# Convolution epilogue reworked: ScalarE unscales in PSUM, VectorE merges by predicate, and the residual is folded into the skip term

A Trainium2 kernel in raw Bass, reviewed for correctness before it was run.

## The reference

~~~python
import numpy as np
import jax
import jax.numpy as jnp
def _softmax(x, axis=-1):
    return jax.nn.softmax(x, axis=axis)
def _gelu(x):
    return jax.nn.gelu(x, approximate=True)
def _silu(x):
    return jax.nn.silu(x)
def _sigmoid(x):
    return jax.nn.sigmoid(x)
def _layernorm(x, axis=-1, eps=1e-05):
    m = jnp.mean(x, axis=axis, keepdims=True)
    v = jnp.var(x, axis=axis, keepdims=True)
    return (x - m) / jnp.sqrt(v + eps)
def _scatter_add(tgt, idx, src, axis=0):
    return tgt.at[idx].add(src)
def _segment_sum(src, seg, n):
    return jax.ops.segment_sum(src, seg, n)
kernel_name = 'mk_cond_resid_d2_seqx_r4_3362b5'
def setup_inputs(seed: int=0):
    np.random.seed(seed)
    _w = jnp.asarray
    def _rec_inputs():
        import jax
        import jax.numpy as jnp
        _rk = jax.random.key(seed)
        x = -0.0003929 + 0.9999 * jax.random.normal(jax.random.fold_in(_rk, 1), (32, 64, 1024), jnp.float32)
        _lenS = 64 - jax.random.randint(jax.random.fold_in(_rk, 7), (32,), 0, max(1, 64 // 4) + 1, jnp.int32)
        _lenS2 = 64 - jax.random.randint(jax.random.fold_in(_rk, 8), (32,), 0, max(1, 64 // 4) + 1, jnp.int32)
        itok_B_8_3872 = jax.random.randint(jax.random.fold_in(_rk, 11), (32,), 8, 3873, jnp.int32)
        itok_B_3_7 = jax.random.randint(jax.random.fold_in(_rk, 12), (32,), 3, 8, jnp.int32)
        return (x, itok_B_8_3872, itok_B_3_7)
    x, itok_B_8_3872, itok_B_3_7 = _rec_inputs()
    def _L0_cond_setup():
        import math
        import jax, jax.numpy as jnp
        import numpy as np
        H, N, B, L = (64, 64, 16, 1024)
        DT_MIN, DT_MAX = (0.001, 0.1)
        def _get_kernel(log_dt, C, log_A_real, A_imag, length):
            Cc = C[..., 0] + 1j * C[..., 1]
            dt = jnp.exp(log_dt)
            A = -jnp.exp(log_A_real) + 1j * A_imag
            dtA = A * dt[:, None]
            P = dtA[:, :, None] * jnp.arange(length, dtype=jnp.float32)
            Cs = Cc * (jnp.exp(dtA) - 1.0) / A
            K = 2.0 * jnp.einsum('hn,hnl->hl', Cs, jnp.exp(P)).real
            return K
        key = jax.random.key(seed)
        ks = jax.random.split(key, 6)
        u = jax.random.normal(ks[0], (B, H, L), dtype=jnp.float32)
        length = jax.random.randint(ks[1], (B,), 0, L)
        log_dt = jax.random.uniform(ks[2], (H,), dtype=jnp.float32) * (math.log(DT_MAX) - math.log(DT_MIN)) + math.log(DT_MIN)
        C = jax.random.normal(ks[3], (H, N, 2), dtype=jnp.float32)
        log_A_real = jnp.log(0.5 * jnp.ones((H, N), dtype=jnp.float32))
        A_imag = math.pi * jnp.broadcast_to(jnp.arange(N, dtype=jnp.float32), (H, N))
        D = jax.random.normal(ks[4], (H,), dtype=jnp.float32)
        return {'u': u, 'length': length, 'log_dt': log_dt, 'C': C, 'log_A_real': log_A_real, 'A_imag': A_imag, 'D': D}
    _L0_cond_all = _L0_cond_setup()
    _L0_cond_in = {k: v for k, v in _L0_cond_all.items() if k in ('log_dt', 'C', 'log_A_real', 'A_imag', 'D')}
    del _L0_cond_all
    def _L1_cond_setup():
        import jax, jax.numpy as jnp
        import numpy as np
        MAX_LORAS, OUT, IN = (8, 1024, 1024)
        B, S = (4, 512)
        key = jax.random.key(seed)
        k1, k2, k3 = jax.random.split(key, 3)
        x = jax.random.normal(k1, (B, S, IN), dtype=jnp.float32)
        weight = jax.random.normal(k2, (MAX_LORAS, OUT, IN), dtype=jnp.float32) * 0.02
        adapter_ids = jax.random.randint(k3, (B,), 0, MAX_LORAS, dtype=jnp.int32)
        return {'x': x, 'weight': weight, 'adapter_ids': adapter_ids}
    _L1_cond_all = _L1_cond_setup()
    _L1_cond_in = {k: v for k, v in _L1_cond_all.items() if k in ('weight',)}
    del _L1_cond_all
    return {'x': x, 'itok_B_8_3872': itok_B_8_3872, 'itok_B_3_7': itok_B_3_7, 'L0_cond_log_dt': _L0_cond_in['log_dt'], 'L0_cond_C': _L0_cond_in['C'], 'L0_cond_log_A_real': _L0_cond_in['log_A_real'], 'L0_cond_A_imag': _L0_cond_in['A_imag'], 'L0_cond_D': _L0_cond_in['D'], 'L1_cond_weight': _L1_cond_in['weight']}
def reference(x, itok_B_8_3872, itok_B_3_7, L0_cond_log_dt, L0_cond_C, L0_cond_log_A_real, L0_cond_A_imag, L0_cond_D, L1_cond_weight):
    import jax
    import jax.numpy as jnp
    def _L0_cond_ref(u, length, log_dt, C, log_A_real, A_imag, D):
        import math
        import jax, jax.numpy as jnp
        import numpy as np
        H, N, B, L = (64, 64, 16, 1024)
        DT_MIN, DT_MAX = (0.001, 0.1)
        def _get_kernel(log_dt, C, log_A_real, A_imag, length):
            Cc = C[..., 0] + 1j * C[..., 1]
            dt = jnp.exp(log_dt)
            A = -jnp.exp(log_A_real) + 1j * A_imag
            dtA = A * dt[:, None]
            P = dtA[:, :, None] * jnp.arange(length, dtype=jnp.float32)
            Cs = Cc * (jnp.exp(dtA) - 1.0) / A
            K = 2.0 * jnp.einsum('hn,hnl->hl', Cs, jnp.exp(P)).real
            return K
        Bq, Hq, Lq = u.shape
        mask = (jnp.arange(Lq) < length[:, None]).astype(u.dtype)
        u_m = u * mask[:, None, :]
        kernel = _get_kernel(log_dt, C, log_A_real, A_imag, Lq)
        n = 2 * Lq
        k_f = jnp.fft.rfft(kernel, n=n)
        u_f = jnp.fft.rfft(u_m, n=n)
        y = jnp.fft.irfft(u_f * k_f, n=n)[..., :Lq]
        y = y + u_m * D[:, None]
        return y * mask[:, None, :]
    def _L1_cond_ref(x, weight, adapter_ids):
        import jax, jax.numpy as jnp
        import numpy as np
        MAX_LORAS, OUT, IN = (8, 1024, 1024)
        B, S = (4, 512)
        w = weight[adapter_ids]
        return jnp.einsum('bsi,boi->bso', x, w)
    x = x + _L0_cond_ref(x, itok_B_8_3872, L0_cond_log_dt, L0_cond_C, L0_cond_log_A_real, L0_cond_A_imag, L0_cond_D)
    x = x + _L1_cond_ref(x, L1_cond_weight, itok_B_3_7)
    return x
_drawn_inputs = setup_inputs
def setup_inputs(seed=0):
    import zlib
    import numpy as np
    out = dict(_drawn_inputs(seed))
    spreads = {'L0_cond_log_A_real': (-0.6931471824645996, 0.2)}
    factors = {}
    for name, (base, spread) in spreads.items():
        noise = np.random.default_rng([zlib.crc32(name.encode()), seed]).standard_normal(out[name].shape)
        drawn = base * np.exp(spread * noise) if base else spread * noise
        out[name] = jnp.asarray(drawn.astype(out[name].dtype))
    for name, factor in factors.items():
        out[name] = (out[name] * factor).astype(out[name].dtype)
    return out
~~~

## The kernel before

This version passed the check below.

Parts that the change does not touch are left out, as marked.

~~~python
import math
from contextlib import ExitStack
import concourse.bass as bass
from concourse import mybir
class Chain:
    def __init__(self, engine, semaphore):
        self.engine, self.semaphore, self.base, self.n = engine, semaphore, 0, 0
    def turn(self, base):
        self.base, self.n = base, 0
    def mark(self, instruction):
        self.n += 1
        instruction.then_inc(self.semaphore, 1)
    def link(self, instruction):
        self.mark(instruction)
        self.engine.wait_ge(self.semaphore, self.base + self.n)
def ssm_conv_then_adapter_kernel(nc, x_in, control_in, params_in, w_in, out):
    f32, f32r, f16, i32 = mybir.dt.float32, mybir.dt.float32r, mybir.dt.float16, mybir.dt.int32
    ALU = mybir.AluOpType
    ACT = mybir.ActivationFunctionType
    AX = mybir.AxisListType.X
    P = 128
    B, H, L = out.shape
    N = P // 2
    NA = w_in.shape[0]
    NB = L // P
    COL = NB * B
    GH = 8
    NG = H // GH
    NPAIR = GH // 2
    S = 32
    KROW = L + P
    COPIES = 32
    RUN = P // COPIES
    Q = 4
    CQ = NB // Q
    SLOTS = (B + NA) // 2
    SURE = B // 2
    POS = 2 * (SLOTS + 1)
    FIELDS = 8
    F_B0, F_B1, F_FIRST, F_ADAPTER, F_TWO, F_ACTIVE, F_NUMBER, F_ODD = range(FIELDS)
    EARLY_QUARTERS = (2, 5)
    WARM_START, WARM_MIDDLE = 26, 12
    PEEL = 4
    HALF = L // 2
    SCALED = 3
    INV_2PI = 1.0 / (2.0 * math.pi)
    TWO_PI_HI = 6.28125
    TWO_PI_LO = 2.0 * math.pi - TWO_PI_HI
    PI_BELOW = 3.141592
# ... lines 50 to 53 left out
    with ctx:
        def sem(name):
            return ctx.enter_context(nc.semaphore(name))
        def tile(where, name, shape, dt=f32):
            return where.enter_context(nc.sbuf_tensor(name, shape, dt))
# ... lines 59 to 77 left out
        w_lo = tile(ctx, "w_lo", [P, NB, L], f32r)
        with ExitStack() as early:
            mag = tile(early, "mag", [P, 2, H, S])
            phase = tile(early, "phase", [P, 2, GH, S])
            turns = tile(early, "turns", [P, 2, GH, S], i32)
            sine = tile(early, "sine", [P, 2, GH, S])
            factor = tile(early, "factor", [P, 2, GH, S])
            swapped = tile(early, "swapped", [P, GH, S])
            left = tile(early, "left", [P, GH, S])
            k_tile = tile(early, "k_tile", [S, GH, S, 2], f16)
            ctl = tile(early, "ctl", [P, 1024])
        w_raw = tile(ctx, "w_raw", [P, NB, L])
        def raw(s, q):
            if isinstance(s, int) and s == 0 and q < 2:
                return w_raw_early[:, CQ * (1 - q):CQ * (2 - q), :]
            return w_raw[:, CQ * q:CQ * (q + 1), :]
        with ExitStack() as early:
            strips = tile(early, "strips", [P, NPAIR, 2, L])
            mid = tile(early, "mid", [P, 2, 2, COL])
            small = tile(early, "small", [P, 38 * H])
        strips16 = strips[:, :, :, :].bitcast(f16).rearrange("p k e (d m two) -> p k e two d m", two=2, d=NB)
        z_hi = tile(ctx, "z_hi", [P, 2, NB, P], f32r)
        z_lo = tile(ctx, "z_lo", [P, 2, NB, P], f32r)
        o_tile = tile(ctx, "o_tile", [P, 2, L])
        taken = [0]
# ... lines 103 to 110 left out
        c_re, c_im = c_ri[:, 0:H], c_ri[:, H:2 * H]
        d_row = params[:, 5 * H:6 * H]
        kint, scale2 = (scratch[:, 2 * i * H:2 * (i + 1) * H].bitcast(i32) for i in (0, 1))
        rest, expm, expd = (scratch[:, 2 * i * H:2 * (i + 1) * H] for i in (2, 3, 4))
        scale2f = scale2.bitcast(f32)
# ... lines 116 to 172 left out
        banks = [ctx.enter_context(nc.psum_tensor(f"bank{i}", [P, 512], f32)) for i in range(8)]
# ... lines 174 to 178 left out
        k_row = nc.dram_tensor("k_row", [H, KROW], f32, kind="Internal")
        k_rows = k_row[:, P:KROW].rearrange("(g h) (a b) -> g a h b", g=NG, a=S)
        k_dram = nc.dram_tensor("k_padded", [H, COPIES, KROW], f32, kind="Internal")
# ... lines 182 to 204 left out
        scale_step = sem("scale_step")
        x_scale_ready, x_hi_ready, x_lo_ready = sem("x_scale_ready"), sem("x_hi_ready"), sem("x_lo_ready")
        k_made, k_scaled_ready = sem("k_made"), sem("k_scaled_ready")
        k_hi_ready, k_out = sem("k_hi_ready"), sem("k_out")
        k_stored, k_copied = sem("k_stored"), sem("k_copied")
        zeros_ready, zeros_stored = sem("zeros_ready"), sem("zeros_stored")
        strip_in = [[sem(f"strip_in{k}_{e}") for e in range(2)] for k in range(NPAIR)]
        conv_done = sem("conv_done")
        masked = sem("masked")
        added, added_last = sem("added"), sem("added_last")
        early_hi_ready, early_lo_ready = sem("early_hi_ready"), sem("early_lo_ready")
        raw_in = [sem(f"raw_in{q}") for q in range(Q)]
        diag_ready = sem("diag_ready")
        w_hi_ready, w_lo_ready = sem("w_hi_ready"), sem("w_lo_ready")
        w_used = sem("w_used")
        z_hi_ready, z_lo_ready = sem("z_hi_ready"), sem("z_lo_ready")
# ... lines 221 to 223 left out
        NCONST = 17
        block = ctx.enter_context(nc.Block())
        def field(engine, s, f, top):
            return engine.value_load(table[0:1, bass.ds(s * FIELDS + f, 1)], min_val=0, max_val=top)
        def slot_loop(engine, body):
            for s in range(1, PEEL):
                body(s, s % 2, s // 2)
            with engine.Fori(PEEL // 2, SURE // 2) as t:
                for par in range(2):
                    body(2 * t + par, par, t)
# ... lines 234 to 247 left out
        def _(sp):
# ... lines 249 to 262 left out
            def load_strips(g, k):
                if g > 0:
                    sp.wait_ge(conv_done, (g - 1) * NPAIR + k + 1)
                for e in range(2):
                    sp.dma_start(strips[:, k, e, :], strip_source(g * GH + 2 * k + e)).then_inc(strip_in[k][e], 16)
# ... lines 268 to 325 left out
        def _(pool):
# ... lines 327 to 354 left out
            constant.link(nc.gpsimd.memset(values[:, 0:1], 1.0))
            pool.wait_ge(params_loaded, 16)
            chain.link(nc.gpsimd.memset(skip_row[:, :], 0.0))
            pool.wait_ge(coef_ready, 2)
            base = chain.n
            PER = 2
            def left_factor(g):
                chain.turn(base + PER * g)
                pool.wait_ge(factor_ready, g + 1)
                if not (isinstance(g, int) and g == 0):
                    pool.wait_ge(k_made, g)
                nc.gpsimd.tensor_copy(skip_row[0:1, :], d_row[0:1, bass.ds(g * GH, GH)]).then_inc(skip_ready, 1)
                chain.link(nc.gpsimd.tensor_tensor(left[:, :, :], factor[:, 0, :, :],
                                                   alpha[:, bass.ds(g * GH, GH)].unsqueeze(2).to_broadcast([P, GH, S]),
                                                   ALU.mult))
                pool.wait_ge(swap_ready, 2 * (g + 1))
                chain.link(nc.gpsimd.tensor_tensor(swapped[:, :, :], swapped[:, :, :],
                                                   beta[:, bass.ds(g * GH, GH)].unsqueeze(2).to_broadcast([P, GH, S]),
                                                   ALU.mult))
                nc.gpsimd.tensor_tensor(left[:, :, :], left[:, :, :], swapped[:, :, :], ALU.add).then_inc(left_ready, 1)
            def add_masked(g, pairs=range(NPAIR)):
                pool.wait_ge(x_loaded, g + 1)
                for k in pairs:
                    n = g * NPAIR + k
                    pool.wait_ge(masked, 2 * (n + 1))
                    nc.gpsimd.tensor_tensor(z_pair[:, bass.ds(n, 1)].rearrange("p o e n -> p (o e n)"),
                                            z_pair[:, bass.ds(n, 1)].rearrange("p o e n -> p (o e n)"),
                                            mid[:, k % 2, :, :].rearrange("p e n -> p (e n)"), ALU.add).then_inc(added, 1)
            left_factor(0)
            left_factor(1)
            left_factor(2)
            add_masked(0, [0, 1, 2])
            with pool.Fori(1, NG - 2) as g:
                left_factor(g + 2)
                add_masked(g - 1, [3])
                add_masked(g, [0, 1, 2])
            add_masked(NG - 3, [3])
            def add_identity(s, quarters=range(Q)):
                for q in quarters:
                    pool.wait_ge(raw_in[q], 16 * (s + 1))
                    for c in range(CQ * q, CQ * (q + 1)):
                        diagonal = raw(s, q)[:, c - CQ * q, c * P:(c + 1) * P]
                        nc.gpsimd.tensor_tensor(diagonal, diagonal,
                                                ident[:, :], ALU.add).then_inc(diag_ready, 1)
            add_masked(NG - 2, [0])
            add_identity(0, [0, 1])
            add_masked(NG - 2, [1, 2, 3])
            add_masked(NG - 1, [0, 1, 2])
            add_identity(0, [2, 3])
            def slot(s):
                first = field(pool, s, F_FIRST, 1)
                with pool.If(first == 1):
                    add_identity(s)
                with pool.Else():
                    pool.wait_ge(diag_ready, NB * s)
                    pool.sem_inc(diag_ready, NB)
            pool.wait_ge(table_ready, 1)
            with pool.Fori(1, SLOTS) as s:
                slot(s)
        @block.scalar
        def _(act):
            def scaled_magnitudes(g):
                for h in range(g * GH, (g + 1) * GH):
                    last = nc.scalar.activation(mag[:, :, h, :], power.rearrange("p (e s) -> p e s", e=2), ACT.Exp,
                                                scale=dre[:, h:h + 1])
                last.then_inc(mag_ready, 1)
            def rest_of_magnitudes():
# ... lines 422 to 447 left out
            def store_k(g):
                act.wait_ge(k_out, g + 1)
                act.dma_start(k_rows[bass.ds(g, 1)].rearrange("o a h b -> (o a) h b"),
                              k_tile[:, :, :, :].rearrange("a h b two -> a h (b two)").bitcast(f32)
                              ).then_inc(k_stored, 16)
            def sum_x(g):
                act.wait_ge(x_loaded, g + 1)
                if not (isinstance(g, int) and g == 0):
                    act.wait_ge(x_bound_summed, g)
                for k in range(NPAIR):
                    nc.scalar.activation(magnitude[:, k, :], z_pair[:, bass.ds(g * NPAIR + k, 1)].rearrange("p o e n -> p (o e n)"),
                                         ACT.Abs, accum_out=x_sums[:, k:k + 1]).then_inc(x_sums_ready, 1)
            def x_high(g):
                act.wait_ge(x_scale_ready, g + 1)
                if not (isinstance(g, int) and g < 2):
                    act.wait_ge(conv_done, (g - 1) * NPAIR)
                nc.scalar.activation(x16[:, bass.ds(g % 2, 1), 0, :].rearrange("p o n -> p (o n)"),
                                     z_group[:, bass.ds(g, 1), :].rearrange("p o n -> p (o n)"), ACT.Copy,
                                     scale=x_scale[:, bass.ds(g, 1)]).then_inc(x_hi_ready, 1)
            sines(0)
            act.wait_ge(zeros_ready, 1)
            act.dma_start(k_row[:, 0:P], mid[0:H, 0, 0, 0:P]
                          ).then_inc(zeros_stored, 16)
            scaled_magnitudes(1)
            sum_x(0)
            exchange(0)
            scaled_magnitudes(2)
            k_high(0)
# ... lines 476 to 480 left out
            k_high(1)
            store_k(1)
            rest_of_magnitudes()
            sines(2)
            exchange(2)
            x_high(1)
            sum_x(2)
            sines(3)
            k_high(2)
            store_k(2)
            exchange(3)
            x_high(2)
            sum_x(3)
            k_high(3)
            store_k(3)
            with act.Fori(4, NG) as g:
                sines(g)
                x_high(g - 1)
                exchange(g)
                sum_x(g)
                k_high(g)
                store_k(g)
            x_high(NG - 1)
            def split_high(s, quarters=range(Q)):
                for q in quarters:
                    act.wait_ge(diag_ready, NB * s + CQ * (q + 1))
                    if not (isinstance(s, int) and s == 0):
                        act.wait_ge(w_used, Q * (s - 1) + q + 1)
                    elif q >= 2:
                        act.wait_ge(w_lo_ready, Q - q)
# ... lines 511 to 513 left out
            def high_parts(b, par, channels, done):
                for j in range(2):
                    nc.scalar.copy(z_hi[:, par, :, j * H + channels.start:j * H + channels.stop],
                                   z_hcb[:, :, channels, bass.ds(b[j], 1)].rearrange("p c h o -> p c (h o)")
                                   ).then_inc(done, 1)
            def gather_high(s, par):
                b = [field(act, s, f, B - 1) for f in (F_B0, F_B1)]
                if not (isinstance(s, int) and s < 2):
                    act.wait_ge(w_used, Q * (s - 1))
                high_parts(b, par, slice(0, H), z_hi_ready)
            def finish(s, par, t):
                act.wait_ge(w_used, Q * (s + 1))
                if not (isinstance(t, int) and t == 0):
                    act.wait_ge(stored[par], 32 * t)
                nc.scalar.copy(o_tile[:, par, 0:HALF], slot_ps[par][0][:, :]).then_inc(out_act, 1)
            def slot(s, par, t):
                gather_high(s, par)
                first = field(act, s, F_FIRST, 1)
                with act.If(first == 1):
                    split_high(s)
                with act.Else():
                    act.wait_ge(w_hi_ready, Q * s)
                    act.sem_inc(w_hi_ready, Q)
                finish(s - 1, 1 - par, t - 1 + par)
            def finish_last(m, par):
                act.wait_ge(w_used, Q * (m + 2))
                act.wait_ge(stored[par], 16 * (m + (1 - par)))
                nc.scalar.copy(o_tile[:, par, 0:HALF], slot_ps[par][0][:, :]).then_inc(out_act, 1)
            split_high(0, [0, 1])
            act.wait_ge(table_ready, 1)
            first_slot = [field(act, 0, f, B - 1) for f in (F_B0, F_B1)]
            act.wait_ge(added, (NG - 1) * NPAIR)
            act.wait_ge(conv_done, (NG - 1) * NPAIR + 2)
            high_parts(first_slot, 0, slice(0, H - GH), early_hi_ready)
            act.wait_ge(added, NG * NPAIR - 1)
            act.wait_ge(added_last, 1)
            high_parts(first_slot, 0, slice(H - GH, H), z_hi_ready)
            split_high(0, [2, 3])
            slot_loop(act, slot)
            last_slot(act, finish_last)
        @block.vector
        def _(dve):
            v = nc.vector
            chain = Chain(dve, dve_step)
            link = chain.link
            steps = Chain(dve, angle_step)
            scale_chain = Chain(dve, scale_step)
            def expm1_parts(x, n):
                k, r, e = kint[:, 0:n], rest[:, 0:n], expm[:, 0:n]
                link(v.tensor_scalar(x, x, -87.0, 88.0, ALU.max, ALU.min))
                link(v.tensor_scalar(k, x, LOG2E, None, ALU.mult))
                link(v.scalar_tensor_tensor(r, k, -LN2_HI, x, ALU.mult, ALU.add))
                link(v.scalar_tensor_tensor(r, k, -LN2_LO, r, ALU.mult, ALU.add))
                link(v.tensor_scalar(e, r, 1.0 / math.factorial(7), None, ALU.mult))
                for d in range(6, 0, -1):
                    link(v.scalar_tensor_tensor(e, e, 1.0 / math.factorial(d), r, ALU.add, ALU.mult))
                link(v.tensor_scalar(scale2[:, 0:n], k, 127.0, float(1 << 23), ALU.add, ALU.mult))
            def reduce_angle(r, k, x, quarters, limits, last, link=link):
                if quarters is None:
                    link(v.tensor_scalar(k, x, INV_2PI, None, ALU.mult))
                else:
                    link(v.tensor_scalar(k, x, INV_2PI, quarters, ALU.mult, ALU.add))
                link(v.scalar_tensor_tensor(x, k, -TWO_PI_HI, x, ALU.mult, ALU.add))
                link(v.scalar_tensor_tensor(r, k, -TWO_PI_LO, x, ALU.mult, ALU.add))
                last(v.tensor_scalar(r, r, *limits, ALU.max, ALU.min))
            v.memset(mid[0:H, 0, 0, 0:P], 0.0).then_inc(zeros_ready, 1)
            dve.wait_ge(params_loaded, 16)
            expm1_parts(exponent, 2 * H)
            link(v.scalar_tensor_tensor(expd, expm, 1.0, scale2f, ALU.add, ALU.mult))
            v.scalar_tensor_tensor(dre, ea, -1.0, dt_, ALU.mult, ALU.mult).then_inc(dre_ready, 1)
            link(v.tensor_tensor(dim, a_im, dt_, ALU.mult))
            chain.mark(v.tensor_copy(phase_dim, dim))
            link(v.tensor_scalar(ang2[:, H:2 * H], dim, 0.5, None, ALU.mult))
            reduce_angle(angle2, kint, ang2, None, (-PI_BELOW, PI_BELOW), lambda i: i.then_inc(angles2, 1))
            dve.wait_ge(consts, NCONST + 1)
            def angles(g):
                steps.turn(4 * g)
                if not (isinstance(g, int) and g == 0):
                    dve.wait_ge(sine_ready, g)
                steps.link(v.tensor_tensor(phase[:, :, :, :],
                                     phase_dim[:, bass.ds(g * GH, GH)].unsqueeze(1).unsqueeze(3).to_broadcast([P, 2, GH, S]),
                                     power.rearrange("p (e s) -> p e s", e=2).unsqueeze(2).to_broadcast([P, 2, GH, S]),
                                     ALU.mult))
                flat = [a[:, :, :, :].rearrange("p e h s -> p (e h s)") for a in (phase, turns, phase)]
                reduce_angle(*flat, quarter, (lowest, highest), lambda i: i.then_inc(angle_ready, 1), steps.link)
            def factors(g):
                dve.wait_ge(sine_ready, g + 1)
                dve.wait_ge(mag_ready, min(g, SCALED) + 1 if isinstance(g, int) else SCALED + 1)
                if not (isinstance(g, int) and g == 0):
                    dve.wait_ge(k_made, g)
# ... lines 604 to 612 left out
            def k_low(g):
                dve.wait_ge(k_scaled_ready, g + 1)
                dve.wait_ge(k_hi_ready, g + 1)
                v.tensor_tensor(k_tile[:, :, :, 1], k_scaled[:, :, :], k_tile[:, :, :, 0], ALU.subtract
                                ).then_inc(k_out, 1)
            def powers_of_two(bound, exponent_, negated, scale, inverse, link):
                link(v.tensor_scalar(exponent_, bound.bitcast(i32), 2.0 ** -23, -0.25, ALU.mult, ALU.add))
                link(v.tensor_scalar(negated, exponent_, 18.0, -2.0 ** 23, ALU.max, ALU.mult))
                v.tensor_scalar(scale, negated, 1.0, 268.0 * 2.0 ** 23, ALU.mult, ALU.add)
                link(v.tensor_scalar(inverse, negated, -1.0, -14.0 * 2.0 ** 23, ALU.mult, ALU.add))
            def x_scales(g):
                scale_chain.turn(4 * g)
                dve.wait_ge(x_bound_summed, g + 1)
                one = bass.ds(g, 1)
                scale_chain.link(v.tensor_reduce(x_bound, x_bound_ps, AX, ALU.max))
                powers_of_two(x_bound, x_exponent[:, 0:1], x_exponent[:, 1:2], x_scale_i[:, one], x_inverse_i[:, one],
                              scale_chain.link)
                v.tensor_scalar(xk_inverse[:, bass.ds(g * GH, GH)], k_inverse[:, bass.ds(g * GH, GH)],
                                x_inverse[:, one], None, ALU.mult).then_inc(x_scale_ready, 1)
            def x_low(g):
                dve.wait_ge(x_hi_ready, g + 1)
                buffer = x16[:, bass.ds(g % 2, 1), :, :].rearrange("p o e n -> p (o e) n")
                v.scalar_tensor_tensor(buffer[:, 1, :], z_group[:, bass.ds(g, 1), :].rearrange("p o n -> p (o n)"),
                                       x_scale[:, bass.ds(g, 1)], buffer[:, 0, :],
                                       ALU.mult, ALU.subtract).then_inc(x_lo_ready, 1)
            def mask_pair(g, k):
                n = g * NPAIR + k
                dve.wait_ge(conv_done, n + 1)
                if not (isinstance(n, int) and n < 2):
                    dve.wait_ge(added, n - 1)
                dve.wait_ge(x_scale_ready, g + 1)
                for e in range(2):
                    v.scalar_tensor_tensor(mid[:, k % 2, e, :], conv_ps[k][:, e * COL:(e + 1) * COL],
                                           xk_inverse[:, bass.ds(2 * n + e, 1)],
                                           mask[:, :, :].rearrange("p c b -> p (c b)"),
                                           ALU.mult, ALU.mult).then_inc(masked, 1)
            angles(0)
            def halves(t):
                return t.rearrange("p (e h) -> p e h", e=2)
            def both(t):
                return t.unsqueeze(1).to_broadcast([P, 2, H])
            c_ri2, product2, crossed2 = (halves(t) for t in (c_ri, product, crossed))
            chain.mark(v.tensor_scalar(dre_clamped, dre, 1.0, None, ALU.mult))
            chain.mark(v.tensor_tensor(product[:, 0:H], ea, ea, ALU.mult))
            link(v.tensor_tensor(product[:, H:2 * H], a_im, a_im, ALU.mult))
            link(v.tensor_tensor(inverse, product[:, 0:H], product[:, H:2 * H], ALU.add))
            link(v.reciprocal(inverse, inverse))
            chain.mark(v.tensor_tensor(product2, c_ri2, both(ea), ALU.mult))
            link(v.tensor_tensor(crossed2, c_ri2, both(a_im), ALU.mult))
            chain.mark(v.tensor_tensor(c_over_a[:, 0:H], crossed[:, H:2 * H], product[:, 0:H], ALU.subtract))
            link(v.scalar_tensor_tensor(c_over_a[:, H:2 * H], crossed[:, 0:H], -1.0, product[:, H:2 * H],
                                        ALU.mult, ALU.subtract))
# ... lines 665 to 699 left out
            link(v.tensor_copy(lens, lens_i))
            link(v.tensor_tensor(mask[:, :, :], lens.unsqueeze(1).to_broadcast([P, NB, B]),
                                 t_iota.unsqueeze(2).to_broadcast([P, NB, B]), ALU.is_gt))
            k_scaled_out(1)
            k_low(1)
            late = slice(SCALED * GH, H)
            v.tensor_tensor(mag[:, :, late, :],
                            dre[:, late].unsqueeze(1).unsqueeze(3).to_broadcast([P, 2, H - SCALED * GH, S]),
                            power.rearrange("p (e s) -> p e s", e=2).unsqueeze(2).to_broadcast([P, 2, H - SCALED * GH, S]),
                            ALU.mult).then_inc(e_ready, 1)
            angles(2)
            factors(2)
            x_scales(1)
            dve.wait_ge(zeros_stored, 16)
            def turn(g):
                if not (isinstance(g, int) and g == 1):
                    factors(g + 2)
                mask_pair(g - 1, NPAIR - 1)
                mask_pair(g, 0)
                x_low(g + 1)
                k_scaled_out(g + 2)
                mask_pair(g, 1)
                k_low(g + 2)
                if not (isinstance(g, int) and g == NG - 3):
                    angles(g + 3)
                x_scales(g + 2)
                mask_pair(g, 2)
            mask_pair(0, 0)
            angles(3)
            x_low(1)
            mask_pair(0, 1)
            k_scaled_out(2)
            k_low(2)
            mask_pair(0, 2)
            factors(3)
            x_scales(2)
            turn(1)
            link(v.tensor_scalar(wrap, ids_i, 0.0, float(NA), ALU.is_lt, ALU.mult))
            link(v.tensor_tensor(ids, ids_i, wrap, ALU.add))
            link(v.tensor_scalar(ids, ids, 0.0, NA - 1.0, ALU.max, ALU.min))
            v.tensor_reduce(least_adapter, ids[0:1, 0:B], AX, ALU.min).then_inc(least_ready, 1)
            with dve.Fori(2, NG - 3) as g:
                turn(g)
            turn(NG - 3)
            mask_pair(NG - 3, NPAIR - 1)
            x_low(NG - 1)
            link(v.tensor_scalar(same, ids[:, 0:B], own, None, ALU.is_equal))
            link(v.tensor_tensor(same, same, below, ALU.mult))
            link(v.reduce_sum(rank, same, AX))
            is_a3 = is_a.rearrange("p (a b) -> p a b", a=NA)
            link(v.tensor_tensor(is_a3, ids[:, 0:B].unsqueeze(1).to_broadcast([B, NA, B]),
                                 iota_a.unsqueeze(2).to_broadcast([B, NA, B]), ALU.is_equal))
            link(v.reduce_sum(count, is_a3, AX))
            link(v.tensor_scalar(pairs_i, count, 0.5, 0.25, ALU.mult, ALU.add))
            link(v.tensor_scalar(less, iota_a, own, None, ALU.is_lt))
            link(v.tensor_tensor(less, less, pairs_i, ALU.mult))
            link(v.reduce_sum(before, less, AX))
            link(v.scalar_tensor_tensor(pos, before, 2.0, rank, ALU.mult, ALU.add))
            link(v.tensor_scalar(match, iota_pos, pos, None, ALU.is_equal))
            v.tensor_copy(values[:, 2:3], own).then_inc(slots_placed, 1)
            mask_pair(NG - 2, 0)
            mask_pair(NG - 2, 1)
            dve.wait_ge(table_rows, 1)
            link(v.tensor_copy(row[0:1, 0:3, :], table_ps[0:1, 0:3 * POS].rearrange("p (f n) -> p f n", f=3)))
            there, batch, adapter = (row[0:1, f, :].rearrange("p (s j) -> p j s", j=2) for f in range(3))
            ns = SLOTS + 1
            out_t = table[0:1, :].rearrange("p (s f) -> p f s", f=FIELDS)
            change, fill = row[0:1, 3, 0:ns], row[0:1, 4, 0:ns]
# ... lines 768 to 800 left out
            def finish(s, par, t):
                dve.wait_ge(w_used, Q * (s + 1))
                if not (isinstance(t, int) and t == 0):
                    dve.wait_ge(stored[par], 32 * t)
                v.tensor_copy(o_tile[:, par, HALF:L], slot_ps[par][1][:, :]).then_inc(out_dve, 1)
            def slot(s, par, t):
                gather_low(s, par)
                first = field(dve, s, F_FIRST, 1)
                with dve.If(first == 1):
                    for q in range(Q):
                        split_low(s, q)
                with dve.Else():
                    dve.wait_ge(w_lo_ready, Q * s)
                    dve.sem_inc(w_lo_ready, Q)
                finish(s - 1, 1 - par, t - 1 + par)
            def finish_last(m, par):
                dve.wait_ge(w_used, Q * (m + 2))
                dve.wait_ge(stored[par], 16 * (m + (1 - par)))
                v.tensor_copy(o_tile[:, par, HALF:L], slot_ps[par][1][:, :]).then_inc(out_dve, 1)
            mask_pair(NG - 2, 2)
            split_low(0, 0)
            mask_pair(NG - 2, 3)
            split_low(0, 1)
            mask_pair(NG - 1, 0)
            mask_pair(NG - 1, 1)
            first_slot = [field(dve, 0, f, B - 1) for f in (F_B0, F_B1)]
            dve.wait_ge(early_hi_ready, 2)
            low_parts(first_slot, 0, slice(0, H - GH), early_lo_ready)
            mask_pair(NG - 1, 2)
            mask_pair(NG - 1, NPAIR - 1)
            dve.wait_ge(masked, 2 * NG * NPAIR)
            dve.wait_ge(x_loaded, NG)
            last_pair = z_pair[:, H // 2 - 1, :, :].rearrange("p e n -> p (e n)")
            v.tensor_tensor(last_pair, last_pair, mid[:, (NPAIR - 1) % 2, :, :].rearrange("p e n -> p (e n)"),
                            ALU.add).then_inc(added_last, 1)
            dve.wait_ge(z_hi_ready, 2)
            low_parts(first_slot, 0, slice(H - GH, H), z_lo_ready)
            for q in (2, 3):
                split_low(0, q)
            slot_loop(dve, slot)
            last_slot(dve, finish_last)
        @block.tensor
        def _(pe):
            mm = nc.tensor.matmul
            def k_rows_made(g):
                pe.wait_ge(left_ready, g + 1)
                pe.wait_ge(skip_ready, g + 1)
                if not (isinstance(g, int) and g == 0):
                    pe.wait_ge(k_scaled_ready, g)
                for i in range(GH):
                    mm(k_ps[0:S, i * S:(i + 1) * S], left[:, i, :], factor[:, 1, i, :], start=(i == 0), stop=False)
                last = mm(k_ps[0:S, 0:GH * S].rearrange("a (h b) -> a h b", b=S)[:, :, 0], corner, skip_row[:, :],
                          start=False, stop=True)
                last.then_inc(k_made, 1)
            def convolve(g, k):
                if k == 0:
                    pe.wait_ge(x_lo_ready, g + 1)
                if not (isinstance(g, int) and g == 0):
                    pe.wait_ge(masked, 2 * ((g - 1) * NPAIR + k + 1))
                for e in range(2):
                    pe.wait_ge(strip_in[k][e], 16 * (g + 1))
                    col = (2 * k + e) * COL
                    for d in range(NB):
                        for k_part, x_part in ((0, 0), (0, 1), (1, 0)):
                            last = mm(conv_ps[k][:, e * COL + d * B:(e + 1) * COL], strips16[:, k, e, k_part, d, :],
                                      x16[:, bass.ds(g % 2, 1), x_part, col:col + (NB - d) * B].rearrange("p o n -> p (o n)"),
                                      start=(d == 0 and k_part == x_part), stop=(d == NB - 1 and k_part == 1))
                last.then_inc(conv_done, 1)
            def sum_x_bound(g):
                pe.wait_ge(x_sums_ready, NPAIR * (g + 1))
                if not (isinstance(g, int) and g == 0):
                    pe.wait_ge(x_scale_ready, g)
                mm(x_bound_ps, ones[:, :], x_sums, start=True, stop=True).then_inc(x_bound_summed, 1)
            pe.wait_ge(consts, NCONST + 1)
            sum_x_bound(0)
            pe.wait_ge(bound_ready, 1)
            mm(k_bound_ps, ones[:, :], c_over_a[:, 0:H], start=True, stop=True).then_inc(k_bound_summed, 1)
            k_rows_made(0)
# ... lines 879 to 895 left out
            for k in range(3):
                convolve(NG - 2, k)
            pe.wait_ge(slots_placed, 1)
            for f in range(3):
                last = mm(table_ps[0:1, f * POS:(f + 1) * POS], values[:, f:f + 1], match, start=True, stop=True)
# ... lines 901 to 904 left out
            def slot(s, par, t):
                pe.wait_ge(z_lo_ready, 2 * (s + 1))
                if not (isinstance(s, int) and s < 2):
                    pe.wait_ge(out_act, s - 1)
                    pe.wait_ge(out_dve, s - 1)
                for q in range(Q):
                    pe.wait_ge(w_lo_ready, Q * s + q + 1)
                    for c in range(CQ * q, CQ * (q + 1)):
                        for left_, right in ((z_hi, w_hi), (z_hi, w_lo), (z_lo, w_hi)):
                            for half in range(2):
                                last = mm(slot_ps[par][half][:, :], left_[:, par, c, :],
                                          right[:, c, half * HALF:(half + 1) * HALF],
                                          start=(c == 0 and left_ is z_hi and right is w_hi),
                                          stop=(c == NB - 1 and left_ is z_lo))
                    last.then_inc(w_used, 1)
            pe.wait_ge(w_hi_ready, 1)
            pe.wait_ge(table_ready, 1)
            for _ in range(WARM_MIDDLE):
                mm(banks[5][:, :], w_hi[:, 0, 0:P], w_hi[:, 0, 0:HALF], start=True, stop=True)
            pe.wait_ge(masked, 2 * NG * NPAIR)
            pe.wait_ge(early_lo_ready, 2)
            slot(0, 0, 0)
            slot_loop(pe, slot)
def kernel(**inputs):
    import numpy as np
    import concourse.bacc as bacc
    from concourse import mybir as mb
    from concourse.bass_utils import run_bass_kernel_spmd
    x = np.asarray(inputs["x"])
    B, H, L = x.shape
    P, GH, Q = 128, 8, 4
    NB = L // P
# ... lines 937 to 940 left out
    NA = w.shape[0]
    arrays = {
        "x": x.reshape(B, H // GH, GH, NB, P).transpose(1, 4, 2, 3, 0).reshape(H // GH, P, GH * NB * B),
        "control": np.concatenate([np.tile(lens, (P, 1)), np.tile(ids, (P, 1)), np.tile(ids, P // B)[:, None]], 1),
        "params": np.concatenate([np.tile(log_dt, (P, 1)), *(np.tile(m.T, (2, 1)) for m in (log_a, a_imag, c[..., 0], c[..., 1])),
                                  np.tile(d, (P, 1))], 1),
# ... lines 947 to 950 left out
    args = [nc.dram_tensor(f"in_{k}", v.shape, mb.dt.from_np(v.dtype), kind="ExternalInput").ap() for k, v in arrays.items()]
    out = nc.dram_tensor("out", (B, H, L), mb.dt.float32, kind="ExternalOutput").ap()
# ... lines 953 to 955 left out
~~~

## The change

The change removes the masked product in `mid` and the GpSimd addition that followed it. The residual becomes part of the convolution by adding 1 to `d_row`. ScalarE then multiplies each finished PSUM bank in place by `xk_inverse`, and VectorE copies the valid positions over `z_pair` with one predicated copy, leaving x where the mask is zero. This takes work off GpSimd and VectorE, and the bank handshake becomes `conv_done`, `unscaled`, `merged`.

~~~diff
--- before.py
+++ after.py
@@ -92,9 +92,10 @@
                 return w_raw_early[:, CQ * (1 - q):CQ * (2 - q), :]
             return w_raw[:, CQ * q:CQ * (q + 1), :]
         with ExitStack() as early:
             strips = tile(early, "strips", [P, NPAIR, 2, L])
-            mid = tile(early, "mid", [P, 2, 2, COL])
+            blank = tile(early, "blank", [P, P])
+            tile(early, "rest_of_blank", [P, 4 * COL - P])
             small = tile(early, "small", [P, 38 * H])
         strips16 = strips[:, :, :, :].bitcast(f16).rearrange("p k e (d m two) -> p k e two d m", two=2, d=NB)
         z_hi = tile(ctx, "z_hi", [P, 2, NB, P], f32r)
         z_lo = tile(ctx, "z_lo", [P, 2, NB, P], f32r)
@@ -209,10 +210,9 @@
         k_stored, k_copied = sem("k_stored"), sem("k_copied")
         zeros_ready, zeros_stored = sem("zeros_ready"), sem("zeros_stored")
         strip_in = [[sem(f"strip_in{k}_{e}") for e in range(2)] for k in range(NPAIR)]
         conv_done = sem("conv_done")
-        masked = sem("masked")
-        added, added_last = sem("added"), sem("added_last")
+        unscaled, merged = sem("unscaled"), sem("merged")
         early_hi_ready, early_lo_ready = sem("early_hi_ready"), sem("early_lo_ready")
         raw_in = [sem(f"raw_in{q}") for q in range(Q)]
         diag_ready = sem("diag_ready")
         w_hi_ready, w_lo_ready = sem("w_hi_ready"), sem("w_lo_ready")
@@ -371,37 +371,21 @@
                 chain.link(nc.gpsimd.tensor_tensor(swapped[:, :, :], swapped[:, :, :],
                                                    beta[:, bass.ds(g * GH, GH)].unsqueeze(2).to_broadcast([P, GH, S]),
                                                    ALU.mult))
                 nc.gpsimd.tensor_tensor(left[:, :, :], left[:, :, :], swapped[:, :, :], ALU.add).then_inc(left_ready, 1)
-            def add_masked(g, pairs=range(NPAIR)):
-                pool.wait_ge(x_loaded, g + 1)
-                for k in pairs:
-                    n = g * NPAIR + k
-                    pool.wait_ge(masked, 2 * (n + 1))
-                    nc.gpsimd.tensor_tensor(z_pair[:, bass.ds(n, 1)].rearrange("p o e n -> p (o e n)"),
-                                            z_pair[:, bass.ds(n, 1)].rearrange("p o e n -> p (o e n)"),
-                                            mid[:, k % 2, :, :].rearrange("p e n -> p (e n)"), ALU.add).then_inc(added, 1)
             left_factor(0)
             left_factor(1)
             left_factor(2)
-            add_masked(0, [0, 1, 2])
-            with pool.Fori(1, NG - 2) as g:
-                left_factor(g + 2)
-                add_masked(g - 1, [3])
-                add_masked(g, [0, 1, 2])
-            add_masked(NG - 3, [3])
+            with pool.Fori(3, NG) as g:
+                left_factor(g)
             def add_identity(s, quarters=range(Q)):
                 for q in quarters:
                     pool.wait_ge(raw_in[q], 16 * (s + 1))
                     for c in range(CQ * q, CQ * (q + 1)):
                         diagonal = raw(s, q)[:, c - CQ * q, c * P:(c + 1) * P]
                         nc.gpsimd.tensor_tensor(diagonal, diagonal,
                                                 ident[:, :], ALU.add).then_inc(diag_ready, 1)
-            add_masked(NG - 2, [0])
-            add_identity(0, [0, 1])
-            add_masked(NG - 2, [1, 2, 3])
-            add_masked(NG - 1, [0, 1, 2])
-            add_identity(0, [2, 3])
+            add_identity(0)
             def slot(s):
                 first = field(pool, s, F_FIRST, 1)
                 with pool.If(first == 1):
                     add_identity(s)
@@ -463,11 +447,20 @@
                     act.wait_ge(conv_done, (g - 1) * NPAIR)
                 nc.scalar.activation(x16[:, bass.ds(g % 2, 1), 0, :].rearrange("p o n -> p (o n)"),
                                      z_group[:, bass.ds(g, 1), :].rearrange("p o n -> p (o n)"), ACT.Copy,
                                      scale=x_scale[:, bass.ds(g, 1)]).then_inc(x_hi_ready, 1)
+            def unscale(g, *pairs):
+                for k in pairs:
+                    n = g * NPAIR + k
+                    act.wait_ge(conv_done, n + 1)
+                    act.wait_ge(x_scale_ready, g + 1)
+                    for e in range(2):
+                        half = conv_ps[k][:, e * COL:(e + 1) * COL]
+                        nc.scalar.activation(half, half, ACT.Copy, scale=xk_inverse[:, bass.ds(2 * n + e, 1)]
+                                             ).then_inc(unscaled, 1)
             sines(0)
             act.wait_ge(zeros_ready, 1)
-            act.dma_start(k_row[:, 0:P], mid[0:H, 0, 0, 0:P]
+            act.dma_start(k_row[:, 0:P], blank[0:H, :]
                           ).then_inc(zeros_stored, 16)
             scaled_magnitudes(1)
             sum_x(0)
             exchange(0)
@@ -483,25 +476,36 @@
             rest_of_magnitudes()
             sines(2)
             exchange(2)
             x_high(1)
+            unscale(0, 0)
             sum_x(2)
             sines(3)
+            unscale(0, 1)
             k_high(2)
             store_k(2)
             exchange(3)
+            unscale(0, 2, 3)
             x_high(2)
             sum_x(3)
+            unscale(1, 0, 1)
             k_high(3)
             store_k(3)
+            unscale(1, 2)
             with act.Fori(4, NG) as g:
                 sines(g)
+                unscale(g - 3, 3)
                 x_high(g - 1)
+                unscale(g - 2, 0)
                 exchange(g)
+                unscale(g - 2, 1)
                 sum_x(g)
                 k_high(g)
                 store_k(g)
+                unscale(g - 2, 2)
+            unscale(NG - 3, 3)
             x_high(NG - 1)
+            unscale(NG - 2, 0, 1)
             def split_high(s, quarters=range(Q)):
                 for q in quarters:
                     act.wait_ge(diag_ready, NB * s + CQ * (q + 1))
                     if not (isinstance(s, int) and s == 0):
@@ -538,16 +542,18 @@
             def finish_last(m, par):
                 act.wait_ge(w_used, Q * (m + 2))
                 act.wait_ge(stored[par], 16 * (m + (1 - par)))
                 nc.scalar.copy(o_tile[:, par, 0:HALF], slot_ps[par][0][:, :]).then_inc(out_act, 1)
-            split_high(0, [0, 1])
+            split_high(0, [0])
+            unscale(NG - 2, 2, 3)
+            split_high(0, [1])
+            unscale(NG - 1, 0, 1)
             act.wait_ge(table_ready, 1)
             first_slot = [field(act, 0, f, B - 1) for f in (F_B0, F_B1)]
-            act.wait_ge(added, (NG - 1) * NPAIR)
-            act.wait_ge(conv_done, (NG - 1) * NPAIR + 2)
+            act.wait_ge(merged, (NG - 1) * NPAIR)
             high_parts(first_slot, 0, slice(0, H - GH), early_hi_ready)
-            act.wait_ge(added, NG * NPAIR - 1)
-            act.wait_ge(added_last, 1)
+            unscale(NG - 1, 2, 3)
+            act.wait_ge(merged, NG * NPAIR)
             high_parts(first_slot, 0, slice(H - GH, H), z_hi_ready)
             split_high(0, [2, 3])
             slot_loop(act, slot)
             last_slot(act, finish_last)
@@ -575,11 +581,12 @@
                     link(v.tensor_scalar(k, x, INV_2PI, quarters, ALU.mult, ALU.add))
                 link(v.scalar_tensor_tensor(x, k, -TWO_PI_HI, x, ALU.mult, ALU.add))
                 link(v.scalar_tensor_tensor(r, k, -TWO_PI_LO, x, ALU.mult, ALU.add))
                 last(v.tensor_scalar(r, r, *limits, ALU.max, ALU.min))
-            v.memset(mid[0:H, 0, 0, 0:P], 0.0).then_inc(zeros_ready, 1)
+            v.memset(blank[0:H, :], 0.0).then_inc(zeros_ready, 1)
             dve.wait_ge(params_loaded, 16)
             expm1_parts(exponent, 2 * H)
+            chain.mark(v.tensor_scalar(d_row, d_row, 1.0, None, ALU.add))
             link(v.scalar_tensor_tensor(expd, expm, 1.0, scale2f, ALU.add, ALU.mult))
             v.scalar_tensor_tensor(dre, ea, -1.0, dt_, ALU.mult, ALU.mult).then_inc(dre_ready, 1)
             link(v.tensor_tensor(dim, a_im, dt_, ALU.mult))
             chain.mark(v.tensor_copy(phase_dim, dim))
@@ -634,19 +641,15 @@
                 buffer = x16[:, bass.ds(g % 2, 1), :, :].rearrange("p o e n -> p (o e) n")
                 v.scalar_tensor_tensor(buffer[:, 1, :], z_group[:, bass.ds(g, 1), :].rearrange("p o n -> p (o n)"),
                                        x_scale[:, bass.ds(g, 1)], buffer[:, 0, :],
                                        ALU.mult, ALU.subtract).then_inc(x_lo_ready, 1)
-            def mask_pair(g, k):
+            def merge_pair(g, k):
                 n = g * NPAIR + k
-                dve.wait_ge(conv_done, n + 1)
-                if not (isinstance(n, int) and n < 2):
-                    dve.wait_ge(added, n - 1)
-                dve.wait_ge(x_scale_ready, g + 1)
-                for e in range(2):
-                    v.scalar_tensor_tensor(mid[:, k % 2, e, :], conv_ps[k][:, e * COL:(e + 1) * COL],
-                                           xk_inverse[:, bass.ds(2 * n + e, 1)],
-                                           mask[:, :, :].rearrange("p c b -> p (c b)"),
-                                           ALU.mult, ALU.mult).then_inc(masked, 1)
+                dve.wait_ge(unscaled, 2 * (n + 1))
+                dve.wait_ge(x_loaded, g + 1)
+                v.copy_predicated(z_pair[:, n, :, :],
+                                  mask[:, :, :].rearrange("p c b -> p (c b)").bitcast(i32).unsqueeze(1).to_broadcast([P, 2, COL]),
+                                  conv_ps[k][:, :].rearrange("p (e n) -> p e n", e=2)).then_inc(merged, 1)
             angles(0)
             def halves(t):
                 return t.rearrange("p (e h) -> p e h", e=2)
             def both(t):
@@ -713,36 +716,36 @@
             dve.wait_ge(zeros_stored, 16)
             def turn(g):
                 if not (isinstance(g, int) and g == 1):
                     factors(g + 2)
-                mask_pair(g - 1, NPAIR - 1)
-                mask_pair(g, 0)
+                merge_pair(g - 1, NPAIR - 1)
+                merge_pair(g, 0)
                 x_low(g + 1)
                 k_scaled_out(g + 2)
-                mask_pair(g, 1)
+                merge_pair(g, 1)
                 k_low(g + 2)
                 if not (isinstance(g, int) and g == NG - 3):
                     angles(g + 3)
                 x_scales(g + 2)
-                mask_pair(g, 2)
-            mask_pair(0, 0)
+                merge_pair(g, 2)
+            merge_pair(0, 0)
             angles(3)
             x_low(1)
-            mask_pair(0, 1)
+            merge_pair(0, 1)
             k_scaled_out(2)
             k_low(2)
-            mask_pair(0, 2)
+            merge_pair(0, 2)
             factors(3)
             x_scales(2)
             turn(1)
             link(v.tensor_scalar(wrap, ids_i, 0.0, float(NA), ALU.is_lt, ALU.mult))
             link(v.tensor_tensor(ids, ids_i, wrap, ALU.add))
             link(v.tensor_scalar(ids, ids, 0.0, NA - 1.0, ALU.max, ALU.min))
             v.tensor_reduce(least_adapter, ids[0:1, 0:B], AX, ALU.min).then_inc(least_ready, 1)
-            with dve.Fori(2, NG - 3) as g:
+            for g in range(2, NG - 3):
                 turn(g)
             turn(NG - 3)
-            mask_pair(NG - 3, NPAIR - 1)
+            merge_pair(NG - 3, NPAIR - 1)
             x_low(NG - 1)
             link(v.tensor_scalar(same, ids[:, 0:B], own, None, ALU.is_equal))
             link(v.tensor_tensor(same, same, below, ALU.mult))
             link(v.reduce_sum(rank, same, AX))
@@ -756,10 +759,10 @@
             link(v.reduce_sum(before, less, AX))
             link(v.scalar_tensor_tensor(pos, before, 2.0, rank, ALU.mult, ALU.add))
             link(v.tensor_scalar(match, iota_pos, pos, None, ALU.is_equal))
             v.tensor_copy(values[:, 2:3], own).then_inc(slots_placed, 1)
-            mask_pair(NG - 2, 0)
-            mask_pair(NG - 2, 1)
+            merge_pair(NG - 2, 0)
+            merge_pair(NG - 2, 1)
             dve.wait_ge(table_rows, 1)
             link(v.tensor_copy(row[0:1, 0:3, :], table_ps[0:1, 0:3 * POS].rearrange("p (f n) -> p f n", f=3)))
             there, batch, adapter = (row[0:1, f, :].rearrange("p (s j) -> p j s", j=2) for f in range(3))
             ns = SLOTS + 1
@@ -816,24 +819,19 @@
             def finish_last(m, par):
                 dve.wait_ge(w_used, Q * (m + 2))
                 dve.wait_ge(stored[par], 16 * (m + (1 - par)))
                 v.tensor_copy(o_tile[:, par, HALF:L], slot_ps[par][1][:, :]).then_inc(out_dve, 1)
-            mask_pair(NG - 2, 2)
+            merge_pair(NG - 2, 2)
             split_low(0, 0)
-            mask_pair(NG - 2, 3)
+            merge_pair(NG - 2, 3)
             split_low(0, 1)
-            mask_pair(NG - 1, 0)
-            mask_pair(NG - 1, 1)
+            merge_pair(NG - 1, 0)
+            merge_pair(NG - 1, 1)
             first_slot = [field(dve, 0, f, B - 1) for f in (F_B0, F_B1)]
             dve.wait_ge(early_hi_ready, 2)
             low_parts(first_slot, 0, slice(0, H - GH), early_lo_ready)
-            mask_pair(NG - 1, 2)
-            mask_pair(NG - 1, NPAIR - 1)
-            dve.wait_ge(masked, 2 * NG * NPAIR)
-            dve.wait_ge(x_loaded, NG)
-            last_pair = z_pair[:, H // 2 - 1, :, :].rearrange("p e n -> p (e n)")
-            v.tensor_tensor(last_pair, last_pair, mid[:, (NPAIR - 1) % 2, :, :].rearrange("p e n -> p (e n)"),
-                            ALU.add).then_inc(added_last, 1)
+            merge_pair(NG - 1, 2)
+            merge_pair(NG - 1, NPAIR - 1)
             dve.wait_ge(z_hi_ready, 2)
             low_parts(first_slot, 0, slice(H - GH, H), z_lo_ready)
             for q in (2, 3):
                 split_low(0, q)
@@ -855,9 +853,9 @@
             def convolve(g, k):
                 if k == 0:
                     pe.wait_ge(x_lo_ready, g + 1)
                 if not (isinstance(g, int) and g == 0):
-                    pe.wait_ge(masked, 2 * ((g - 1) * NPAIR + k + 1))
+                    pe.wait_ge(merged, (g - 1) * NPAIR + k + 1)
                 for e in range(2):
                     pe.wait_ge(strip_in[k][e], 16 * (g + 1))
                     col = (2 * k + e) * COL
                     for d in range(NB):
@@ -920,9 +918,9 @@
             pe.wait_ge(w_hi_ready, 1)
             pe.wait_ge(table_ready, 1)
             for _ in range(WARM_MIDDLE):
                 mm(banks[5][:, :], w_hi[:, 0, 0:P], w_hi[:, 0, 0:HALF], start=True, stop=True)
-            pe.wait_ge(masked, 2 * NG * NPAIR)
+            pe.wait_ge(merged, NG * NPAIR)
             pe.wait_ge(early_lo_ready, 2)
             slot(0, 0, 0)
             slot_loop(pe, slot)
 def kernel(**inputs):
~~~

## The check

The check is the build for the chip, then a run in the instruction-level simulator with its race detector on. The run must end, and the outputs must be finite and agree with the reference within bounds. The ways it can end:

A. it passes
B. a data race: two accesses to the same memory (SBUF, PSUM or DRAM) that nothing orders, a PSUM bank conflict among them
C. a semaphore race: a wait that different increments can meet, or an increment or clear that is not ordered with a wait and can change what the wait sees
D. deadlock or hang: instructions wait on each other for ever, whether the build finds the cycle, the simulator stops, or the run times out
E. NaN or inf turns up in an output or on the way
F. wrong values: finite, but they differ from the reference by more than the check allows
G. a read of memory that was never written or still holds another tile's data, or an access out of bounds
H. the build refuses the kernel: no space, an operand or instruction that the hardware rules do not allow, or a check of the builder such as low-precision accumulation
I. the chip stops the program with an error

## The review, before the run

**Engine order and cycles (highest risk).** Before the change, VectorE took a pair straight after `conv_done`. Now each pair also needs a ScalarE step at a fixed place in ScalarE's stream, so every `unscale` must be compared with its `merge_pair`.

- Steady state: ScalarE trip G pairs with `turn(G-2)`; write g = G-2.
  - ScalarE runs `sines(G)`, unscale (g-1,3), `x_high(g+1)`, unscale (g,0), `exchange(G)`, unscale (g,1), `sum_x`, `k_high`, `store_k`, unscale (g,2).
  - VectorE runs `factors(G)`, merge (g-1,3), merge (g,0), `x_low(g+1)`, `k_scaled_out(G)`, merge (g,1), `k_low(G)`, `angles`, `x_scales(G)`, merge (g,2).
  - These agree if the hidden TensorE order runs `convolve(g, 0)` before `k_rows_made(g + 2)` and `convolve(g, 1)` before `sum_x_bound(g + 2)`. VectorE's order suggests that it does.
- Prologue, ScalarE: `unscale(0, 0)`, `sum_x(2)`, `sines(3)`, `unscale(0, 1)`, `k_high(2)`, `store_k(2)`, `exchange(3)`, and only then `unscale(0, 2, 3)`.
- Prologue, VectorE: `merge_pair(0, 0)`, `angles(3)`, `x_low(1)`, `merge_pair(0, 1)`, `k_scaled_out(2)`, `k_low(2)`, `merge_pair(0, 2)`, and only then `factors(3)`.

The prologue deserves the least trust. `merge_pair(0, 2)` has n = 2 and waits `unscaled >= 6`. Before `exchange(3)`, ScalarE has issued two pairs of two increments, so `unscaled` stands at 4.

The body of `exchange` is not shown, but its data dependency can be inferred. GpSimd multiplies `swapped` only by `beta`, which is one value per head, and adds it to `factor[:, 0] * alpha`. So `swapped` must already hold magnitude times sine, which is the other half of `factor`. `exchange(3)` therefore needs `factors(3)`.

That closes a cycle. ScalarE waits in `exchange(3)` for `factors(3)`. VectorE stands in front of `factors(3)` at `merge_pair(0, 2)`, waiting for `unscale(0, 2, 3)`, which comes after `exchange(3)`. The old `mask_pair(0, 2)` needed no ScalarE step behind `exchange(3)`, so the same order was harmless then. `exchange(2)` is safe because `factors(2)` precedes every merge.

**PSUM banks.** TensorE increments `conv_done` after both halves. ScalarE rewrites the bank, and VectorE reads after `unscaled >= 2 * (n + 1)`. TensorE reuses the bank after `pe.wait_ge(merged, (g - 1) * NPAIR + k + 1)`. No two engines share a bank unordered. Totals: 64 increments of `unscaled` and 32 of `merged`, matching `NG * NPAIR`. Each semaphore has one producing engine.

**z_hi over strips.** The dropped wait `conv_done >= (NG - 1) * NPAIR + 2` is replaced by `unscale(NG - 1, 0, 1)`, which reaches the same count. z_hi spans the strips of pair 0 and z_lo those of pair 1, at 8 KiB each. Safe.

**Reads of z.** The gathers wait `merged` at 28 and then 32. `sum_x`, `x_high` and `x_low` of a group precede its convolutions, so x is consumed before being overwritten.

**d_row.** The add is marked on `dve_step`, and the next link waits for it. GpSimd reads `d_row` after `coef_ready`, which should follow the later VectorE chain. The k bound is hidden; if it uses `d_row`, it sees the new value.

**Space.** `blank` plus `rest_of_blank` take 128 + 896 = 1024 floats, exactly the old `mid`, so later addresses stay put.

**Operands.** `copy_predicated` gets `[P, 2, COL]` three times and an integer view of a 0/1 mask. Only one data input is in PSUM, within the Trainium skill's PSUM page rule of at most one PSUM tensor input for VectorE. Replacing the VectorE `Fori` by `range` gives integer n; the chains use `turn`, so their bases hold.

**Numerics.** The convolution is causal, so valid outputs do not see masked inputs. Selecting the convolution with D + 1 equals x plus the masked result. Three fp16 products keep enough bits.

Chances: A 0.10, B 0.03, C 0.01, D 0.77, E 0.01, F 0.03, G 0.01, H 0.04, I 0.00.

Forecast: D

## The result

The version deadlocked.

~~~text
DeadlockException: Deadlock detected!
simulate(): machine quiescent with 5 timeline(s) still parked — deadlock:
  core 0 I-115: parked on SemWait { wait: SyncWait { sync_type: semaphore, id: 137, ant_name: Some("k_stored"), wait_mode: sem_ge_imm, wait_value: Some(64), wait_reg: None }, receive_overhead_ns: 0 }
  core 0 I-1500: parked on SemWait { wait: SyncWait { sync_type: semaphore, id: 121, ant_name: Some("factor_ready"), wait_mode: sem_ge_reg, wait_value: None, wait_reg: Some("Pool_tmp_1497") }, receive_overhead_ns: 8 }
  core 0 I-1697: parked on SemWait { wait: SyncWait { sync_type: semaphore, id: 121, ant_name: Some("factor_ready"), wait_mode: sem_ge_imm, wait_value: Some(4), wait_reg: None }, receive_overhead_ns: 4 }
  core 0 I-2915: parked on SemWait { wait: SyncWait { sync_type: semaphore, id: 150, ant_name: Some("unscaled"), wait_mode: sem_ge_imm, wait_value: Some(6), wait_reg: None }, receive_overhead_ns: 11 }
  core 0 I-4377: parked on SemWait { wait: SyncWait { sync_type: semaphore, id: 123, ant_name: Some("left_ready"), wait_mode: sem_ge_reg, wait_value: None, wait_reg: Some("PE_tmp_4374") }, receive_overhead_ns: 12 }
  Core 0: DVE waits for ACT, ACT waits for DVE.
  The program has branches, so an instruction said to be still to come may never run.
  Core 0: DVE is stuck at I-2915 (EventSemaphore, just before kernel.py:649): unscaled (Sem150) is 4 and must be >= 6. ACT I-1702 (Activation, kernel.py:458) would add 1, but comes 4 instructions after I-1697, where ACT is stuck; 35 more instructions would add to it.
  Core 0: ACT is stuck at I-1697 (EventSemaphore, just before kernel.py:425): factor_ready (Sem121) is 3 and must be >= 4. DVE I-2920 (TensorTensor, kernel.py:611) would add 1, but comes 3 instructions after I-2915, where DVE is stuck; 4 more instructions would add to it.
  Core 0: PE is stuck at I-4377 (EventSemaphore, just before kernel.py:849): left_ready (Sem123) is 3 and must be >= 4. PL I-1535 (TensorTensor, kernel.py:374) would add 1, but comes 10 instructions after I-1500, where PL is stuck.
  Core 0: PL is stuck at I-1500 (EventSemaphore, just before kernel.py:366): factor_ready (Sem121) is 3 and must be >= 4. DVE I-2920 (TensorTensor, kernel.py:611) would add 1, but comes 3 instructions after I-2915, where DVE is stuck; 4 more instructions would add to it.
  Core 0: SP is stuck at I-115 (DMACopy, kernel.py:260): k_stored (Sem137) is 48 and must be >= 64. ACT I-1729 (DMACopy, kernel.py:434) would add 16, but comes 24 instructions after I-1697, where ACT is stuck; 1 more instruction would add to it.
~~~

## The repair

A later version passed the same check. Against the failing version:

~~~diff
--- before.py
+++ after.py
@@ -477,20 +477,21 @@
             sines(2)
             exchange(2)
             x_high(1)
             unscale(0, 0)
             sum_x(2)
             sines(3)
             unscale(0, 1)
             k_high(2)
             store_k(2)
+            unscale(0, 2)
             exchange(3)
-            unscale(0, 2, 3)
+            unscale(0, 3)
             x_high(2)
             sum_x(3)
             unscale(1, 0, 1)
             k_high(3)
             store_k(3)
             unscale(1, 2)
             with act.Fori(4, NG) as g:
                 sines(g)
                 unscale(g - 3, 3)
~~~

## Why

The fault is an order of work between ScalarE and VectorE in the straight-line prologue. The change made a merge depend on a ScalarE step that stands behind a ScalarE wait for later VectorE work.

VectorE runs, in this order: `merge_pair(0, 1)`, `k_scaled_out(2)`, `k_low(2)`, `merge_pair(0, 2)`, `factors(3)`. ScalarE runs: `unscale(0, 1)`, `k_high(2)`, `store_k(2)`, `exchange(3)`, `unscale(0, 2, 3)`.

`merge_pair(0, 2)` has n = 0 * 4 + 2 = 2, so `dve.wait_ge(unscaled, 2 * (n + 1))` needs 6. Each pair gives two increments, and ScalarE has passed `unscale(0, 0)` and `unscale(0, 1)`. The semaphore therefore stands at 4. The next two increments are in `unscale(0, 2, 3)`, behind `exchange(3)`.

ScalarE is stuck before them on `factor_ready`, which is 3 and must be 4. The line it waits at is not printed, but it falls among the definitions left out after `rest_of_magnitudes`. By count it belongs to `exchange(3)`: the awaited unscale comes only a few instructions later. The missing increment is at kernel.py:611, inside `factors(3)`, which VectorE reaches only after `merge_pair(0, 2)`. The tool says the same: "DVE waits for ACT, ACT waits for DVE."

The other three parked engines are victims:

- GpSimd waits for `factor_ready >= 4` in `left_factor(3)`, the first trip of `pool.Fori(3, NG)`.
- TensorE waits for `left_ready >= 4` in `k_rows_made(3)`, which GpSimd would supply.
- SP waits for `k_stored` at 64 and finds 48, because `store_k(3)` lies behind ScalarE's stop.

Before the change, `mask_pair(0, 2)` stood at the same place in front of `factors(3)`. It waited for `conv_done`, `added` and `x_scale_ready`, which come from TensorE, GpSimd and VectorE itself. No ScalarE step behind `exchange(3)` was in its path, so the order did no harm.

The repair moves `unscale(0, 2)` in front of `exchange(3)` and leaves `unscale(0, 3)` behind it. The semaphore now reaches 6 before ScalarE waits for `factors(3)`, so VectorE passes the merge and makes the factors.

The moved call opens no new cycle. It needs `conv_done >= 3` and `x_scale_ready >= 1`. In the earlier passing version VectorE already needed `conv_done >= 3` before `factors(3)`, so the third convolution cannot depend on those factors.

Pair 3 may stay behind. `merge_pair(0, 3)` is called from `turn(1)`, after `factors(3)`.

Both lines of the repair belong to the cure, and it is a real cure, because no wait was weakened. The rest of the change has nothing to do with the hang and stayed in the version that passed: the 1 added to `d_row`, `blank`, `copy_predicated`, and `range` in place of `Fori`.

The evidence does not settle whether `unscale(0, 3)` could also move ahead of `exchange(3)`. The TensorE order that decides it is left out, and no run of that variant is shown.

## On a chip

By the code, a chip would hang as well: ScalarE and VectorE each hold a semaphore wait whose increment lies behind the other's wait, and no timing can break that. The Trainium skill's page "Debugging Trainium Hangs" lists an unsatisfiable set of semaphore waits as a cause of kernel hangs, which end when the execute times out. No run on a chip is shown.

## The review in hindsight

The forecast was right, and it named the cycle that the tool reports. The deciding step was to write out the prologues of ScalarE and VectorE one above the other and count: `merge_pair(0, 2)` needs 6, and "`unscaled` stands at 4". The tool prints the same 4 and 6.

The body of `exchange` was not shown. The review inferred its dependence on `factors(3)` from what GpSimd does with `swapped`. The report confirms it: ScalarE is parked on `factor_ready`, which is 3 and must be 4.

It also saw why the old code survived: `mask_pair(0, 2)` had no ScalarE step behind `exchange(3)` in its path. It cleared the steady-state loop on a stated assumption about the hidden TensorE order, and the repaired version passed with that loop unchanged. No real flaw stands out.

## What to carry to other kernels

When a step moves to another engine, its consumer takes on every wait that stands in front of the step in that engine's stream. Write both streams side by side, and for each wait count the increments issued before the producer's own next wait on later work of the consumer, whether direct or through another engine. Do this for the peeled prologue and epilogue as well as for the loop body: here the loop order was sound and the hand-written prologue was not.
